# A change to a kernel

A Trainium2 kernel in raw Bass. Each change is traced through the code before it is run; then its result is given, and at the end why.

## The inputs

From the reference program:

~~~python
kernel_name = 'mk_conv_seq_d1_conv_nhwc64_566d78'
_drawn_inputs = setup_inputs
def setup_inputs(seed: int = 0):
    np.random.seed(seed)
    _w = jnp.asarray
    def _rec_inputs():
        import jax
        import jax.numpy as jnp
        _gk = jax.random.key(seed)
        x = 7.22e-05 + 1 * jax.random.normal(jax.random.fold_in(_gk, 1), (8, 128, 128, 64), jnp.float32)
        return x
    x = _rec_inputs()
    def _L0_conv_setup():
        import jax, jax.numpy as jnp
        import numpy as np
        KR = 3
        def _neighborhood(x):
            B, H, W, C = x.shape
            xp = jnp.pad(x, ((0, 0), (1, 1), (1, 1), (0, 0)))
            views = [xp[:, 1 + i:1 + i + H, 1 + j:1 + j + W, :] for i in (-1, 0, 1) for j in (-1, 0, 1)]
            return jnp.stack(views, axis=3)
        def _conv(x, w, b):
            return jax.lax.conv_general_dilated(x, w, window_strides=(1, 1), padding='SAME', dimension_numbers=('NHWC', 'HWIO', 'NHWC')) + b
        key = jax.random.key(seed)
        ks = jax.random.split(key, 10)
        B, H, W, D = (8, 128, 128, 64)
        g = lambda k, shape, fan: jax.random.normal(k, shape, jnp.float32) * np.float32(1.0 / np.sqrt(fan))
        return {'x': jax.random.normal(ks[0], (B, H, W, D), jnp.float32), 'Q_P': g(ks[1], (D, D), D), 'K_P': g(ks[2], (D, D), D), 'V_P': g(ks[3], (D, D), D), 'ff1_kernel': g(ks[4], (3, 3, D, D), 9 * D), 'ff1_bias': jax.random.normal(ks[5], (D,), jnp.float32) * 0.01, 'ff2_kernel': g(ks[6], (3, 3, D, 2 * D), 9 * D), 'ff2_bias': jax.random.normal(ks[7], (2 * D,), jnp.float32) * 0.01, 'ff3_kernel': g(ks[8], (3, 3, 2 * D, D), 9 * 2 * D), 'ff3_bias': jax.random.normal(ks[9], (D,), jnp.float32) * 0.01}
    _L0_conv_all = _L0_conv_setup()
    _L0_conv_in = {k: v for k, v in _L0_conv_all.items() if k in ('Q_P', 'K_P', 'V_P', 'ff1_kernel', 'ff1_bias', 'ff2_kernel', 'ff2_bias', 'ff3_kernel', 'ff3_bias', )}
    del _L0_conv_all
    return {
        "x": x,
        "L0_conv_Q_P": _L0_conv_in["Q_P"],
        "L0_conv_K_P": _L0_conv_in["K_P"],
        "L0_conv_V_P": _L0_conv_in["V_P"],
        "L0_conv_ff1_kernel": _L0_conv_in["ff1_kernel"],
        "L0_conv_ff1_bias": _L0_conv_in["ff1_bias"],
        "L0_conv_ff2_kernel": _L0_conv_in["ff2_kernel"],
        "L0_conv_ff2_bias": _L0_conv_in["ff2_bias"],
        "L0_conv_ff3_kernel": _L0_conv_in["ff3_kernel"],
        "L0_conv_ff3_bias": _L0_conv_in["ff3_bias"],
    }
def setup_inputs(seed=0):
    import zlib
    import numpy as np
    out = dict(_drawn_inputs(seed))
    spreads = {}
    factors = {'L0_conv_ff1_bias': 21.716, 'L0_conv_ff2_bias': 8.0, 'L0_conv_ff3_bias': 8.0}
    for name, (base, spread) in spreads.items():
        noise = np.random.default_rng([zlib.crc32(name.encode()), seed]).standard_normal(out[name].shape)
        drawn = base * np.exp(spread * noise) if base else spread * noise
        out[name] = jnp.asarray(drawn.astype(out[name].dtype))
    for name, factor in factors.items():
        out[name] = (out[name] * factor).astype(out[name].dtype)
    return out
~~~

## The kernel

This version passes the check below. Parts that the changes do not touch are left out, as marked.

~~~python
from contextlib import ExitStack
import concourse.bass as bass
from concourse import mybir
import numpy as np
F32 = mybir.dt.float32
F32R = mybir.dt.float32r
BF16 = mybir.dt.bfloat16
ALU = mybir.AluOpType
ACT = mybir.ActivationFunctionType
AX_X = mybir.AxisListType.X
IMAGES, H, W, C = 8, 128, 128, 64
PAIRS = IMAGES // 2
BAND = 8
BANDS = H // BAND
STEPS = BANDS + 1
ALL_STEPS = PAIRS * STEPS
PATCH = 8
HALO = PATCH + 2
KEYS = HALO * HALO
PATCHES = W // PATCH
GROUP = 4
GROUPS = PATCHES // GROUP
HALF = PATCHES // 2
# ... lines 24 to 31 stand in the diff
FULL = slice(0, 128)
LOWER, UPPER = slice(0, C), slice(C, 128)
STREAMS = (2, 1, 0, 3)
# ... lines 35 to 46 stand in the diff
    return (0, 1) if k == DRAIN else (0, RP)
def pairs3(k):
# ... lines 49 to 53 left out
def build(nc, x_bands, x_keys, qt2, kt, vbd, w1, w2, w3, b1, b2, b3, window, eye, eye16, out):
    with ExitStack() as ctx:
        def sb(name, shape, dt):
            return ctx.enter_context(nc.sbuf_tensor(name, shape, dt))
        def pb(name, shape):
            return ctx.enter_context(nc.psum_tensor(name, shape, F32))
        def sem(name):
            return ctx.enter_context(nc.semaphore(name))
# ... lines 62 to 67 left out
        w2l = sb("w2l", [128, 4, 4, 128], F32R)
# ... lines 69 to 80 left out
        rq = sb("rq", [128, PATCHES, C], F32)
        negmax = sb("negmax", [128, GROUPS, GROUP], F32)
        expsum = sb("expsum", [128, GROUPS, GROUP], F32)
# ... lines 84 to 90 stand in the diff
        m2_sb = sb("m2_sb", [128, 2, RP, 2, WT], F32)
        size = RP * 2 * W
# ... lines 93 to 103 left out
        raws = []
# ... lines 105 to 107 left out
            at += n
        half1 = work[:, at:at + 512].rearrange("c (i s n) -> c i s n", i=2, s=2)
# ... lines 110 to 120 stand in the diff
        w_ready = sem("w_ready")
        zeroed = sem("zeroed")
        pool_zeroed = sem("pool_zeroed")
        qk_done = sem("qk_done")
        qk_ready = sem("qk_ready")
        xc_in = sem("xc_in")
        xk_in = sem("xk_in")
        xr_in = sem("xr_in")
        r_done = [sem(f"r{i}_done") for i in range(2)]
        xs_in = sem("xs_in")
        v_done = sem("v_done")
        r_ready = sem("r_ready")
        scores_done = sem("scores_done")
        max_done = sem("max_done")
        exp_done = sem("exp_done")
        inv_done = sem("inv_done")
        prob_ready = sem("prob_ready")
        turned = sem("turned")
        probt_ready = sem("probt_ready")
        mixed = sem("mixed")
        y_ready = sem("y_ready")
        t_ready = sem("t_ready")
# ... lines 143 to 145 left out
        phase_begun = sem("phase_begun")
        act_read = sem("act_read")
        dve_read = sem("dve_read")
        sum_done = sem("sum_done")
        relu_done = sem("relu_done")
        dt_done = sem("dt_done")
        du_high = sem("du_high")
        du_low = sem("du_low")
        d_done = {CONV1: sem("du_done"), ODD: sem("dodd_done"), EVEN: sem("deven_done")}
        out_ready = sem("out_ready")
        sent = sem("sent")
        t_kept = sem("t_kept")
        u_kept = sem("u_kept")
        v_kept = sem("v_kept")
# ... lines 160 to 177 stand in the diff
            return G * ACT_READS + (which + 1 + ACT_READS - ACT_READS * behind - (1 if G is FINAL else 0))
        def middle_read(G, which, behind=0):
            n = {CONV1: 1, CONV3: 3, ODD: 5, EVEN: 6}[which]
            return G * DVE_READS + (n + DVE_READS - DVE_READS * behind - (2 if G is FINAL else 0))
        def outer_read(G, which, behind=0):
            n = {CONV1: 2, CONV3: 4, ODD: 7, EVEN: 8}[which]
            return G * DVE_READS + (n + DVE_READS - DVE_READS * behind - (2 if G is FINAL else 0))
        def relus(G, which, behind=0):
            return G * RELUS + ({CONV1: 1, ODD: 2, EVEN: 3}[which] - RELUS * behind)
# ... lines 187 to 193 stand in the diff
            wait(stage, 1)
            engine.tensor_tensor(mid[:, 0], half, g1, ALU.add)
# ... lines 196 to 219 left out
        def _(sp):
# ... lines 221 to 225 left out
            def load_xc(b):
                sp.dma_start(xc[:], x_bands[b]).then_inc(xc_in, 16)
            def load_xs(b):
                for rows, image in ((LOWER, UPPER), (UPPER, LOWER)):
                    sp.dma_start(xs[rows], x_bands[b][image, 1:1 + BAND, 1 + W // 2:1 + W]).then_inc(xs_in, 16)
            def load_xk(b):
                sp.dma_start(xk[:], x_keys[b]).then_inc(xk_in, 16)
            def load_xr(b):
                for i in range(2):
                    for odd, rows in ((i, LOWER), (1 - i, UPPER)):
                        sp.dma_start(xr[rows, :, i],
                                     x_bands[b][i * C:i * C + C, 1 + odd:1 + BAND:2, 1:1 + W]).then_inc(xr_in, 16)
            def keep(to, at, par, lo):
                for i, rows, image in ((0, FULL, FULL), (1, LOWER, UPPER), (1, UPPER, LOWER)):
                    sp.dma_start(kept[rows, to, at:at + 2, i],
                                 tf[image, par, lo:lo + 2, i, 1:1 + W]).then_inc(carried, 16)
            def keep_first(to, par):
                keep(to, 2, par, 0)
            def keep_last(to, par):
# ... lines 245 to 266 stand in the diff
                sp.wait_ge(out_ready, G + 1)
                first = (G + p) * RP
                if k == 1:
                    to = slots[:, bass.ds(first - RP, 12)].rearrange("c (n s) i w -> c n s i w", s=6)[:, :, 0:2]
                    sp.dma_start(to, sums[CONV3].rearrange("c (n s) i w -> c n s i w", n=2)).then_inc(sent, 16)
# ... lines 272 to 296 stand in the diff
                    sp.dma_start(t[:, 0:1].bitcast(F32), t[:, RP:RP + 1].bitcast(F32)).then_inc(u_kept, 16)
            schedule(sp, step)
            store(FINAL, PAIRS - 1, LAST)
            sp.wait_ge(sent, 16 * (FINAL + 2))
# ... lines 301 to 315 stand in the diff
                near, far = xc[:, 1:1 + BAND, 1:65], xs[:]
# ... lines 317 to 323 stand in the diff
            banks = [[both[:, n, 0:GROUP * KEYS].rearrange("q (a n) -> q a n", n=KEYS) for n in range(2)]
                     for both in score_banks]
            def masks(half):
                mask = window_sb[:].rearrange("q (o n) -> q o n", o=1).broadcast_to([128, GROUP, KEYS])
                for n, swap in ((0, False), (1, True)):
                    for rows in (LOWER, UPPER):
                        to = (UPPER if rows is LOWER else LOWER) if swap else rows
                        nc.tensor.matmul(banks[half][n][to], eye16_sb[rows, rows], mask[rows], start=True, stop=False)
            def scores(b, half):
                for a in range(GROUP):
                    for n, swap in ((0, False), (1, True)):
                        patch = half * HALF + n * GROUP + a
                        for rows in (LOWER, UPPER):
                            to = (UPPER if rows is LOWER else LOWER) if swap else rows
                            mm = nc.tensor.matmul(banks[half][n][to, a], rq[rows, patch],
                                                  xc[rows, :, patch * PATCH:patch * PATCH + HALO],
# ... lines 340 to 347 stand in the diff
                        last = nc.tensor.transpose(score_banks[half][0:KEYS, n, a * C:(a + 1) * C],
                                                   prob[rows, 2 * half + a // GROUP, a % GROUP], eye_sb[rows, rows])
                        if a == HALF - 1:
                            last.then_inc(turned, 1)
            def mix(b, half):
                if half == 0:
                    pe.wait_ge(xk_in, b * 16 + 16)
                pe.wait_ge(probt_ready, b * 2 + (half + 1))
                for a in range(HALF):
                    patch = half * HALF + a
                    for i, image in enumerate((LOWER, UPPER)):
# ... lines 359 to 366 stand in the diff
                    for i, image in ((1, UPPER), (0, LOWER)):
                        to = UPPER if odd != i else LOWER
                        bank = far_banks[to, i].rearrange("c (a r s) -> c a r s", r=RP, s=PATCH)
                        mm = nc.tensor.matmul(bank, v_sb[image, image], moving[image, :, odd::2], start=True, stop=True)
                        mm.then_inc(v_done, 1)
            def tap1(k, i, m, n, rows, o, s, start, stop):
# ... lines 373 to 375 left out
                bank = conv_banks[:, i if m in (1, 2) else 2 + i]
                mm = nc.tensor.matmul(bank[(LOWER, UPPER)[o], n * 256 + lo * 64:n * 256 + hi * 64],
                                      w1f[i][rows, m, s, o * C:o * C + C], dt[rows, lo + s:hi + s, m, i],
# ... lines 379 to 394 stand in the diff
                for n, m in enumerate((0, 3) if outer else (2, 1)):
                    for i, rows, o in ((0, LOWER, 0), (0, UPPER, 1), (1, UPPER, 0), (1, LOWER, 1)):
# ... lines 397 to 407 stand in the diff
                bank = conv_banks[:, bank_of(CONV3, j)]
                def tap(odd, s, start, stop):
                    rows, source = (LOWER, UPPER)[odd], (dodd, deven)[s % 2]
# ... lines 411 to 428 left out
            def tap2(k, which, j, rows, s, w, d, start, stop):
                lo, hi = pairs2(k)
                spans = [(lo, hi)]
                if k == 0 and (which, rows) == (EVEN, LOWER) and s == 0:
                    spans = [(0, 1), (2, RP)]
# ... lines 434 to 444 stand in the diff
                    pe.wait_ge(du_high, G * 2 + 1)
# ... lines 446 to 459 stand in the diff
                pe.wait_ge(du_low, G * 2 + (j // 2 + 1))
                for s in range(2):
# ... lines 462 to 474 left out
            pe.wait_ge(const_in, 16 * 9)
            nc.tensor.matmul(near_banks[:, 0, 0:C], qt_sb[:], kt_sb[:], start=True, stop=True).then_inc(qk_done, 1)
# ... lines 477 to 565 stand in the diff
        def _(act):
            def exps(b, g):
                act.wait_ge(max_done, b * GROUPS + (g + 1))
                for a in range(GROUP):
                    last = nc.scalar.activation(prob[:, g, a], score_banks[g // 2][:, g % 2, a * KEYS:(a + 1) * KEYS],
                                                ACT.Exp, bias=negmax[:, g, a:a + 1],
                                                accum_out=expsum[:, g, a:a + 1])
                last.then_inc(exp_done, 1)
            def keep_y(b, half):
                act.wait_ge(mixed, b * 2 + (half + 1))
                nc.scalar.copy(y[:, half * HALF:half * HALF + HALF],
                               near_banks[:, half].rearrange("c (a n) -> c a n", n=C)).then_inc(y_ready, 1)
# ... lines 578 to 584 stand in the diff
                               score_banks[half][0:KEYS].rearrange("n i (a q) -> n i a q", q=C)).then_inc(probt_ready, 1)
            def keep_u2(G, k):
                lo, hi = pairs1(k)
                act.wait_ge(conv1_done, G * 8 + 4)
                act.wait_ge(dve_read, middle_read(G, ODD, 1))
                nc.scalar.copy(m2_sb[:, 0, lo:hi].rearrange("c s i w -> c i s w"),
                               conv_banks[:, 0:2, lo * 64:hi * 64].rearrange("c i (s w) -> c i s w",
                                                                             w=WT)).then_inc(act_read, 1)
            def keep_m2(G, k, which):
                lo, hi = pairs(which, k)
                act.wait_ge(tile_done, filled(G, which, 0))
                if which == CONV3:
# ... lines 597 to 603 stand in the diff
                act.wait_ge(d_done[CONV1], parts(G, 1, 1))
                lo, hi = pairs1(k)
                to = relued[CONV1]
                rows = LOWER if k == DRAIN else FULL
# ... lines 608 to 621 left out
            def u_high(G, k, part):
                act.wait_ge(d_done[CONV1], parts(G, part))
                if part == 0:
                    act.wait_ge(u_kept, G * 32 + 32)
                streams, n = PARTS[part], new_slots(CONV1, k)
# ... lines 627 to 668 stand in the diff
            schedule(act, step)
            keep_m2(FINAL, LAST, CONV3)
        @block.vector
        def _(dve):
            def max_scores(b, g):
                dve.wait_ge(scores_done, b * 8 + (4 * (g // 2) + 4))
                nc.vector.tensor_reduce(negmax[:, g],
                                        score_banks[g // 2][:, g % 2, 0:GROUP * KEYS].rearrange("q (a n) -> q a n",
                                                                                                n=KEYS),
                                        AX_X, ALU.max, negate=True).then_inc(max_done, 1)
            def scale(b, g):
                dve.wait_ge(exp_done, b * GROUPS + (g + 1))
                nc.vector.reciprocal(expinv[:, g], expsum[:, g]).then_inc(inv_done, 1)
                dve.wait_ge(inv_done, b * GROUPS + (g + 1))
                inv = expinv[:, g].rearrange("q (a o) -> q a o", o=1).broadcast_to([128, GROUP, KEYS])
                nc.vector.tensor_tensor(prob[:, g], prob[:, g], inv, ALU.mult).then_inc(prob_ready, 1)
# ... lines 685 to 694 left out
            def finish(G, k, b):
                lo, hi = pairs3(k)
                dve.wait_ge(dve_read, outer_read(G, CONV3))
                dve.wait_ge(carried, carries(k, b))
                o = sums[CONV3][:, lo:hi]
                nc.vector.scalar_tensor_tensor(o, o, 0.0, kept[:, k % 2, lo:hi], ALU.max,
                                               ALU.add).then_inc(out_ready, 1)
            def transform(to, src, slots, part, done):
                if part == 0:
                    x1, x2 = (src[:, 0:slots, :, c:c + W - 1:2] for c in (1, 2))
                    nc.vector.tensor_tensor(to[:, 0:slots, 2], x2, x1, ALU.subtract)
                    nc.vector.tensor_tensor(to[:, 0:slots, 1], x1, x2, ALU.add).then_inc(done, 1)
                else:
                    x0, x2 = (src[:, 0:slots, :, c:c + W].rearrange("c s i (w m) -> c m s i w", m=2) for c in (0, 2))
                    outer = to[:, 0:slots, 0:4:3].rearrange("c s m i w -> c m s i w")
                    nc.vector.tensor_tensor(outer, x0, x2, ALU.subtract).then_inc(done, 1)
            def t_inputs(G, b, par, part):
                if part == 0:
# ... lines 713 to 718 stand in the diff
                streams, n = PARTS[part], new_slots(CONV1, k)
                nc.vector.tensor_tensor(dul[:, 1:n + 1, streams], du[:, 0:n, streams],
# ... lines 721 to 727 stand in the diff
                dve.wait_ge(tile_done, filled(G, which, 1))
                if which == CONV3:
                    dve.wait_ge(sent, G * 16 + 16)
                if which == CONV3:
                    nc.vector.scalar_tensor_tensor(left, m1, bias[:, 2:3], m2, ALU.add, ALU.add)
                    nc.vector.scalar_tensor_tensor(right, m1, bias[:, 2:3], m2, ALU.add,
                                                   ALU.subtract).then_inc(dve_read, 1)
# ... lines 735 to 759 left out
            def outer3(G, k):
                lo, hi = pairs3(k)
                dve.wait_ge(tile_done, filled(G, CONV3, 3))
                dve.wait_ge(dve_read, middle_read(G, CONV3))
                for n in range(2):
                    m = conv_banks[:, bank_of(CONV3, 2 + n)].rearrange("c (s i w) -> c s i w", i=2, w=WT)[:, lo:hi]
                    o = sums[CONV3][:, lo:hi, :, n::2]
                    last = nc.vector.tensor_tensor(o, m, o, ALU.add)
# ... lines 768 to 774 stand in the diff
                nc.vector.tensor_tensor(both, m03, both, ALU.add).then_inc(dve_read, 1)
            def inputs(G, k, which, part, behind=0):
                if part == 0:
                    dve.wait_ge(relu_done, relus(G, which, behind))
                    if which != CONV1:
                        dve.wait_ge(v_kept, G * 32 + (32 - 32 * behind))
                transform(d_new[which], relued[which], new_slots(which, k), part, d_done[which])
# ... lines 782 to 785 left out
                    nc.vector.memset(tf[:, i, :, :, c:c + 1], 0.0)
# ... lines 787 to 846 stand in the diff
                    for which in (ODD, EVEN):
                        for part in range(2):
# ... lines 849 to 854 left out
        def _(pool):
# ... lines 856 to 863 left out
            for i, (credit, n) in enumerate((
# ... lines 865 to 871 stand in the diff
    from concourse.bass_utils import run_bass_kernel_spmd
    given = {n.removeprefix("L0_conv_"): np.asarray(a) for n, a in inputs.items()}
# ... lines 874 to 887 left out
    w1 = np.zeros((128, 2, 3, 128), f32)
    w2 = np.zeros((128, 4, 3, 128), f32)
    w3 = np.zeros((128, 4, 3, 128), f32)
# ... lines 891 to 938 left out
~~~

## The check

Each version is built for the chip and then run in the instruction-level simulator with its race detector on. The run must end, and the outputs must be finite and agree with the reference within bounds. A version can fail by a data race, a semaphore race, a deadlock, NaN or inf, wrong values, a read of memory that it has not written, or a refusal by the build. The simulator fills memory that was never written with NaN and refuses most reads of bytes that still belong to an earlier tile.

## Change 1, to the kernel above

~~~diff
--- before.py
+++ after.py
@@ -24,8 +24,8 @@
 WP = W + 2
 WT = W // 2
 RP = BAND // 2
-LOADS = PAIRS * BANDS + 3
 RUN = PAIRS * BANDS
+LOADS = RUN + 1
 FINAL = RUN + 1
 DRAIN, LAST = BANDS, BANDS + 1
 NEG = -3.0e38
@@ -35,12 +35,12 @@
 PARTS = (slice(1, 3), slice(0, 4, 3))
 CONV1, CONV3, ODD, EVEN = range(4)
 FILLS = 12
-ORDER3 = (0, 2, 1, 3)
 ACT_READS, DVE_READS, RELUS = 4, 8, 3
 def fill_of(which, j):
     return j if which == CONV3 else 4 + 2 * j + (which == EVEN)
 def bank_of(which, j):
-    return ORDER3.index(j) if which == CONV3 else 2 * (which == EVEN) + j % 2
+    return j if which == CONV3 else 2 * j + (which == EVEN)
+V, MIX, ASK = 1, 2, 3
 def pairs1(k):
     return (0, 1) if k == DRAIN else (0, RP)
 def pairs2(k):
@@ -84,7 +84,7 @@
         expinv = sb("expinv", [128, GROUPS, GROUP], F32)
         prob = sb("prob", [128, GROUPS, GROUP, KEYS], F32)
         probt = sb("probt", [KEYS, 2, 2, HALF, C], F32)
-        y = rq
+        y = sb("y", [128, PATCHES, C], F32)
         tf = sb("tf", [128, 2, RP, 2, WP], F32)
         kept = sb("kept", [128, 2, RP, 2, W], F32)
         relued = {w: sb(f"relued{w}", [128, RP, 2, WP], F32) for w in (CONV1, ODD, EVEN)}
@@ -110,11 +110,16 @@
         half2, half3 = (work[:, at + n:at + n + 512].rearrange("c (s n) -> c s n", s=4) for n in (512, 1024))
         w2_mid = dodd[:].rearrange("c s m i w -> c (s m i w)")[:, 0:1024].rearrange("c (m s n) -> c m s n", m=2, s=4)
         conv_banks = pb("conv_banks", [128, 4, 512])
-        near_banks = pb("near_banks", [128, 2, 512])
-        far_banks = pb("far_banks", [128, 2, 512])
+        side_banks = pb("side_banks", [128, 4, 512])
+        near_banks, far_banks = side_banks[:, 0:2], side_banks[:, 2:4]
+        r_banks = conv_banks[:, 2:4]
         score_banks = (near_banks, far_banks)
+        def conv2_bank(which, j):
+            return (conv_banks if j < 2 else side_banks)[:, bank_of(which, j % 2)]
         const_in = sem("const_in")
-        w_in = sem("w_in")
+        w1_in = sem("w1_in")
+        w2_in = sem("w2_in")
+        w3_in = sem("w3_in")
         w1_stage = [sem(f"w1{i}_stage") for i in range(2)]
         w2_stage = sem("w2_stage")
         w3_stage = sem("w3_stage")
@@ -160,18 +165,21 @@
         carried = sem("carried")
         block = ctx.enter_context(nc.Block())
         def schedule(eng, step):
-            def pair(p):
+            def pair(p, last=False):
                 g0 = p * BANDS
-                step(g0 + 1, p, 1, g0 + 2, 0, True)
-                with eng.Fori(0, (BANDS - 2) // 2) as h:
+                step(g0 + 1, p, 1, g0 + 2, 0, ASK)
+                with eng.Fori(0, (BANDS - 2) // 2 - (2 if last else 0)) as h:
                     for j in range(2):
-                        step(g0 + h * 2 + (2 + j), p, 2 + j, g0 + h * 2 + (3 + j), 1 - j, True)
-            step(0, None, 0, 1, 1, True)
+                        step(g0 + h * 2 + (2 + j), p, 2 + j, g0 + h * 2 + (3 + j), 1 - j, ASK)
+            step(0, None, 0, 1, 1, ASK)
             with eng.Fori(0, PAIRS - 1) as p:
                 pair(p)
-                step(p * BANDS + BANDS, p, 0, p * BANDS + (BANDS + 1), 1, True)
-            pair(PAIRS - 1)
-            step(RUN, PAIRS - 1, DRAIN, RUN, 0, False)
+                step(p * BANDS + BANDS, p, 0, p * BANDS + (BANDS + 1), 1, ASK)
+            pair(PAIRS - 1, True)
+            for n, att in enumerate((ASK, MIX, V, 0)):
+                G = RUN - 4 + n
+                step(G, PAIRS - 1, 2 + n % 2, G + 1, 1 - n % 2, att)
+            step(RUN, PAIRS - 1, DRAIN, RUN, 0, 0)
         def filled(G, which, j):
             return G * FILLS + (fill_of(which, j) + 1)
         def act_reads(G, which, behind=0):
@@ -187,7 +195,7 @@
         def parts(G, part, behind=0):
             return G * 2 + (part + 1 + 2 - 2 * behind)
         def carries(k, b):
-            return b * 96 + (48 if k == DRAIN else -48)
+            return b * 96 - {DRAIN: 0, LAST: 96}.get(k, 48)
         def split_weights(engine, wait, raw, wh, wl, mid, half, stage):
             g0, g1, g2 = (raw[:, :, t] for t in range(3))
             engine.tensor_tensor(half, g0, g2, ALU.add).then_inc(stage, 1)
@@ -245,22 +253,25 @@
                 keep(to, 0, par, 2)
             load_xc(0)
             load_xs(0)
+            sp.dma_start(raws[0], w1).then_inc(w1_in, 16)
+            for rows, other in ((LOWER, UPPER), (UPPER, LOWER)):
+                sp.dma_start(raws[1][rows], w1[other]).then_inc(w1_in, 16)
             load_xk(0)
+            sp.dma_start(raws[2], w2).then_inc(w2_in, 16)
             load_xr(0)
-            sp.dma_start(raws[0], w1).then_inc(w_in, 16)
-            for rows, other in ((LOWER, UPPER), (UPPER, LOWER)):
-                sp.dma_start(raws[1][rows], w1[other]).then_inc(w_in, 16)
-            for dst, src in zip(raws[2:], (w2, w3)):
-                sp.dma_start(dst, src).then_inc(w_in, 16)
-            sp.wait_ge(r_done[1], 2)
-            load_xs(1)
-            sp.wait_ge(scores_done, 8)
-            load_xc(1)
-            sp.wait_ge(mixed, 2)
-            load_xk(1)
+            sp.dma_start(raws[3], w3).then_inc(w3_in, 16)
+            for b in range(2):
+                sp.wait_ge(scores_done, b * 8 + 8)
+                load_xs(b + 1)
+                load_xc(b + 1)
+                sp.wait_ge(mixed, b * 2 + 2)
+                load_xk(b + 1)
             sp.wait_ge(t_ready, 2)
             load_xr(1)
             keep_first(1, 0)
+            sp.wait_ge(scores_done, 24)
+            load_xs(3)
+            load_xc(3)
             slots = out.rearrange("c g s i w -> c (g s) i w")
             def store(G, p, k):
                 lo, hi = pairs3(k)
@@ -272,25 +283,26 @@
                 else:
                     sp.dma_start(slots[:, bass.ds(first, hi - lo)], sums[CONV3][:, lo:hi]).then_inc(sent, 16)
             def step(G, p, k, b, par, att):
+                if att >= V:
+                    sp.wait_ge(t_ready, b * 2 + 2)
+                    load_xr(b + 1)
+                if att >= ASK:
+                    sp.wait_ge(scores_done, b * 8 + 24)
+                    load_xs(b + 3)
+                    load_xc(b + 3)
                 sp.wait_ge(conv1_done, G * 8 + 8)
                 sp.dma_start(dt[:, 0:1], dt[:, RP:RP + 1]).then_inc(t_kept, 16)
-                if att:
-                    sp.wait_ge(scores_done, b * 8 + 8)
-                    load_xs(b + 1)
-                    load_xc(b + 1)
+                if att >= MIX:
+                    sp.wait_ge(mixed, b * 2 + 4)
+                    load_xk(b + 2)
                 sp.wait_ge(tile_done, filled(G, CONV3, 3))
                 sp.dma_start(dodd[:, 0:2], dodd[:, RP:RP + 2]).then_inc(v_kept, 16)
                 sp.dma_start(deven[:, 0:1], deven[:, RP:RP + 1]).then_inc(v_kept, 16)
                 if p is not None:
                     store(G, p, k)
-                if att:
-                    sp.wait_ge(mixed, b * 2 + 2)
-                    load_xk(b + 1)
-                    sp.wait_ge(t_ready, b * 2 + 2)
-                    load_xr(b + 1)
                 if k != DRAIN:
                     keep_last(k % 2, k % 2)
-                if att:
+                if att >= V:
                     keep_first(k % 2, par)
                 sp.wait_ge(tile_done, filled(G, EVEN, 3))
                 for t in (duh, dul):
@@ -301,15 +313,14 @@
             sp.wait_ge(t_kept, 16 * (FINAL + 1))
             sp.wait_ge(u_kept, 32 * (FINAL + 1))
             sp.wait_ge(v_kept, 32 * FINAL)
-            sp.wait_ge(carried, 48 * (1 + 2 * RUN))
-            sp.wait_ge(xk_in, 16 * (LOADS - 1))
-            sp.wait_ge(xs_in, 32 * (LOADS - 1))
-            sp.wait_ge(xr_in, 64 * (LOADS - 1))
-            sp.wait_ge(xc_in, 16 * (LOADS - 1))
+            sp.wait_ge(carried, 48 * 2 * RUN)
+            sp.wait_ge(xk_in, 16 * LOADS)
+            sp.wait_ge(xs_in, 32 * LOADS)
+            sp.wait_ge(xr_in, 64 * LOADS)
+            sp.wait_ge(xc_in, 16 * LOADS)
         @block.tensor
         def _(pe):
-            def await_band(b):
-                pe.wait_ge(t_ready, b * 2)
+            def await_r(b):
                 pe.wait_ge(xc_in, b * 16 + 16)
                 pe.wait_ge(xs_in, b * 32 + 32)
             def r_product(b):
@@ -317,7 +328,7 @@
                 for n, band, done, swap in ((0, near, r_done[0], False), (1, far, r_done[1], True)):
                     for rows in (LOWER, UPPER):
                         to = (UPPER if rows is LOWER else LOWER) if swap else rows
-                        bank = far_banks[to, n].rearrange("c (a r s) -> c a r s", r=PATCH, s=PATCH)
+                        bank = r_banks[to, n].rearrange("c (a r s) -> c a r s", r=PATCH, s=PATCH)
                         nc.tensor.matmul(bank, qk[rows],
                                          band[rows].rearrange("c r (a s) -> c a r s", s=PATCH),
                                          start=True, stop=True).then_inc(done, 1)
@@ -340,8 +351,6 @@
                                                   start=False, stop=a == GROUP - 1)
                             if a == GROUP - 1:
                                 mm.then_inc(scores_done, 1)
-            def await_prob(b, half):
-                pe.wait_ge(prob_ready, b * GROUPS + (2 * half + 2))
             def turn(b, half):
                 for a in range(HALF):
                     for n, rows in enumerate((LOWER, UPPER)):
@@ -359,8 +368,6 @@
                         last = nc.tensor.matmul(near_banks[image, half, a * C:(a + 1) * C], xk[:, patch, image],
                                                 probt[:, half, i if a < GROUP else 1 - i, a], start=True, stop=True)
                 last.then_inc(mixed, 1)
-            def await_y(b):
-                pe.wait_ge(y_ready, b * 2 + 2)
             def v_product(b):
                 moving = y[:].rearrange("c a (r s) -> c a r s", s=PATCH)
                 for odd in range(2):
@@ -379,16 +386,11 @@
                                       start=start, stop=stop)
                 if stop:
                     mm.then_inc(conv1_done, 1)
-            def await_conv1(G, b, outer):
-                pe.wait_ge(dt_done, b * 2 - (0 if outer else 1))
-                if outer:
-                    pe.wait_ge(dve_read, outer_read(G, EVEN, 1))
-                else:
-                    pe.wait_ge(t_kept, G * 16 + 16)
-                    pe.wait_ge(dve_read, outer_read(G, ODD, 1))
-            def wholes(k, outer, first):
+            def wholes(k, outer, first, ahead=None):
                 for n, m in enumerate((0, 3) if outer else (2, 1)):
                     for i in range(2):
+                        if ahead and n == i == 1:
+                            ahead()
                         for o in ((0,) if k == DRAIN else (0, 1)):
                             tap1(k, i, m, n, FULL, o, o, first and n == 0, n == 1 and (k == DRAIN or not first))
             def quarters(k, outer, first):
@@ -397,11 +399,9 @@
                         if o == 1 or k != DRAIN:
                             tap1(k, i, m, n, rows, o, 1 - o, n == 0 and (first or k == DRAIN), n == 1 and not first)
             def conv3_tile(G, k, j, ahead=None):
-                if G is FINAL:
-                    pe.wait_ge(dve_read, outer_read(RUN, EVEN if j % 2 else ODD))
-                elif j == 0:
-                    pe.wait_ge(dve_read, middle_read(G, CONV1))
-                elif j == 1:
+                if j == 0:
+                    pe.wait_ge(dve_read, middle_read(RUN, EVEN) if G is FINAL else middle_read(G, CONV1))
+                elif j == 2 and G is not FINAL:
                     pe.wait_ge(dve_read, outer_read(G, CONV1))
                 lo, hi = pairs3(k)
                 m, part = STREAMS[j], j // 2
@@ -434,11 +434,11 @@
                 if k == 0 and (which, rows) == (ODD, UPPER) and s == 1:
                     spans = [(1, RP)]
                 for lo, hi in spans:
-                    mm = nc.tensor.matmul(conv_banks[:, bank_of(which, j), lo * 128:hi * 128],
+                    mm = nc.tensor.matmul(conv2_bank(which, j)[:, lo * 128:hi * 128],
                                           w[rows, STREAMS[j], 2 * (which == EVEN) + s],
                                           d[rows, lo + s:hi + s, STREAMS[j]], start=start, stop=stop)
                 return mm
-            def begin2(G, k, j, ahead=None):
+            def begin2(G, k, j, b, att):
                 if j == 0:
                     pe.wait_ge(act_read, act_reads(G, CONV3))
                     pe.wait_ge(dve_read, middle_read(G, CONV3))
@@ -446,14 +446,18 @@
                 elif j == 1:
                     pe.wait_ge(dve_read, outer_read(G, CONV3))
                 elif j == 2:
-                    pe.wait_ge(act_read, act_reads(G, EVEN))
+                    if att == ASK:
+                        pe.wait_ge(probt_ready, b * 2 + 5)
+                    elif att == MIX:
+                        pe.wait_ge(y_ready, b * 2 + 4)
                     pe.wait_ge(du_high, G * 2 + 2)
                 elif j == 3:
-                    pe.wait_ge(dve_read, middle_read(G, EVEN))
+                    if att == ASK:
+                        pe.wait_ge(probt_ready, b * 2 + 6)
+                    elif att:
+                        pe.wait_ge(t_ready, b * 2 + 2)
                 for s in range(2):
                     for w in (w2h, w2l):
-                        if ahead and s == 1 and w is w2l:
-                            ahead()
                         tap2(k, EVEN, j, LOWER, 1 - s, w, duh, s == 0 and w is w2h, False)
                         tap2(k, ODD, j, UPPER, s, w, duh, s == 0 and w is w2h, False)
             def go_on2(G, k, j):
@@ -477,89 +481,124 @@
             pe.wait_ge(qk_ready, 1)
             pe.wait_ge(xc_in, 16)
             pe.wait_ge(xs_in, 32)
-            r_product(0)
-            masks(0)
-            pe.wait_ge(r_ready, 1)
-            scores(0, 0)
-            pe.wait_ge(r_ready, 2)
-            masks(1)
-            scores(0, 1)
-            for half in range(2):
-                await_prob(0, half)
-                turn(0, half)
-            for half in range(2):
-                mix(0, half)
-            await_y(0)
-            v_product(0)
+            for b in range(3):
+                if b:
+                    await_r(b)
+                    pe.wait_ge(r_ready, b * 2)
+                    pe.sem_inc(phase_begun)
+                r_product(b)
+                if b:
+                    pe.wait_ge(probt_ready, b * 2)
+                    pe.sem_inc(phase_begun)
+                masks(0)
+                pe.wait_ge(r_ready, b * 2 + 1)
+                scores(b, 0)
+                masks(1)
+                pe.wait_ge(r_ready, b * 2 + 2)
+                scores(b, 1)
+                for half in range(2):
+                    pe.wait_ge(prob_ready, b * GROUPS + (2 * half + 2))
+                    turn(b, half)
+                if b < 2:
+                    pe.wait_ge(probt_ready, b * 2 + 2)
+                    mix(b, 0)
+                    mix(b, 1)
+                    pe.wait_ge(y_ready, b * 2 + 2)
+                if b == 0:
+                    v_product(0)
+                    pe.wait_ge(t_ready, 2)
             pe.wait_ge(w_ready, 3)
             pe.wait_ge(pool_zeroed, 1)
-            await_band(1)
+            pe.wait_ge(probt_ready, 6)
+            pe.wait_ge(dt_done, 2)
+            await_r(3)
+            def await_next(G, b, att):
+                if G is not RUN:
+                    pe.wait_ge(dve_read, middle_read(G, EVEN))
+                    if att:
+                        pe.wait_ge(dt_done, b * 2 + 2)
+                    else:
+                        pe.wait_ge(t_kept, G * 16 + 32)
+                    if att == ASK:
+                        await_r(b + 3)
+            def await_v(G, b, att):
+                if att:
+                    pe.wait_ge(dve_read, outer_read(G, EVEN, 1))
+                    pe.wait_ge(y_ready, b * 2 + 2)
+                if att == ASK:
+                    pe.wait_ge(r_ready, b * 2 + 6)
+            def await_turn(b):
+                pe.wait_ge(y_ready, b * 2 + 4)
+                pe.wait_ge(prob_ready, b * GROUPS + 3 * GROUPS)
+            def values_and_scores(b, att):
+                if att:
+                    v_product(b)
+                if att == ASK:
+                    masks(0)
+                    scores(b + 2, 0)
+                    pe.wait_ge(t_ready, b * 2 + 2)
+                    pe.sem_inc(phase_begun)
+                    masks(1)
+                    scores(b + 2, 1)
             def step(G, k, b, att):
-                if att:
-                    r_product(b)
-                    masks(0)
-                await_conv1(G, b, False)
+                if att == ASK:
+                    r_product(b + 2)
                 if k in (0, DRAIN):
-                    wholes(k, False, True)
+                    wholes(k, False, True, lambda: await_v(G, b, att))
                     quarters(k, False, False)
-                    if att:
-                        pe.wait_ge(r_ready, b * 2 + 2)
-                        pe.sem_inc(phase_begun)
-                        scores(b, 0)
-                        masks(1)
-                        scores(b, 1)
-                    await_conv1(G, b, True)
+                    values_and_scores(b, att)
                     wholes(k, True, True)
                     quarters(k, True, False)
                 else:
-                    pe.sem_inc(phase_begun)
                     quarters(k, False, True)
-                    pe.wait_ge(r_ready, b * 2 + 1)
-                    pe.sem_inc(phase_begun)
-                    scores(b, 0)
-                    wholes(k, False, False)
-                    await_conv1(G, b, True)
-                    pe.wait_ge(r_ready, b * 2 + 2)
-                    pe.sem_inc(phase_begun)
+                    wholes(k, False, False, lambda: await_v(G, b, att))
+                    if att:
+                        v_product(b)
                     quarters(k, True, True)
-                    masks(1)
-                    scores(b, 1)
+                    if att == ASK:
+                        masks(0)
+                        scores(b + 2, 0)
+                        pe.wait_ge(t_ready, b * 2 + 2)
+                        pe.sem_inc(phase_begun)
+                        masks(1)
+                        scores(b + 2, 1)
                     wholes(k, True, False)
-                for j in range(4):
-                    conv3_tile(G, k, j, (lambda: await_prob(b, 0)) if att and j == 3 else None)
-                if att:
-                    turn(b, 0)
-                begin2(G, k, 0)
+                conv3_tile(G, k, 0)
+                conv3_tile(G, k, 1)
+                if att >= MIX:
+                    if att == ASK:
+                        pe.wait_ge(exp_done, b * GROUPS + (2 * GROUPS + 2))
+                    mix(b + 1, 0)
+                    mix(b + 1, 1)
+                conv3_tile(G, k, 2)
+                conv3_tile(G, k, 3, (lambda: await_turn(b)) if att == ASK else None)
+                if att == ASK:
+                    turn(b + 2, 0)
+                    turn(b + 2, 1)
+                begin2(G, k, 0, b, att)
                 go_on2(G, k, 0)
-                begin2(G, k, 1, (lambda: await_prob(b, 1)) if att else None)
-                if att:
-                    turn(b, 1)
+                begin2(G, k, 1, b, att)
                 go_on2(G, k, 1)
                 end2(G, k, 0)
                 end2(G, k, 1)
-                if att:
-                    mix(b, 0)
-                    mix(b, 1)
-                begin2(G, k, 2)
+                begin2(G, k, 2, b, att)
                 go_on2(G, k, 2)
-                if att:
-                    await_y(b)
-                    pe.sem_inc(phase_begun)
-                    v_product(b)
-                begin2(G, k, 3)
+                begin2(G, k, 3, b, att)
                 go_on2(G, k, 3)
                 end2(G, k, 2)
-                end2(G, k, 3, (lambda: await_band(b + 1)) if k != DRAIN else None)
-            def pair(g0):
-                step(g0 + 1, 1, g0 + 2, True)
-                with pe.Fori(0, BANDS - 2) as h:
-                    step(g0 + h + 2, 2, g0 + h + 3, True)
-            step(0, 0, 1, True)
-            with pe.Fori(0, PAIRS - 1) as p:
+                end2(G, k, 3, lambda: await_next(G, b, att))
+            def pair(g0, last=False):
+                step(g0 + 1, 1, g0 + 2, ASK)
+                with pe.Fori(0, BANDS - 2 - (3 if last else 0)) as h:
+                    step(g0 + h + 2, 2, g0 + h + 3, ASK)
+            step(0, 0, 1, ASK)
+            for p in range(PAIRS - 1):
                 pair(p * BANDS)
-                step(p * BANDS + BANDS, 0, p * BANDS + (BANDS + 1), True)
-            pair(RUN - BANDS)
-            step(RUN, DRAIN, RUN, False)
+                step(p * BANDS + BANDS, 0, p * BANDS + (BANDS + 1), ASK)
+            pair(RUN - BANDS, True)
+            for n, att in enumerate((MIX, V, 0)):
+                step(RUN - 3 + n, 2, RUN - 2 + n, att)
+            step(RUN, DRAIN, RUN, 0)
             for j in range(4):
                 conv3_tile(FINAL, LAST, j)
         @block.scalar
@@ -578,7 +617,7 @@
             def keep_r(b, half):
                 act.wait_ge(r_done[half], b * 2 + 2)
                 nc.scalar.copy(rq[:, half * HALF:half * HALF + HALF],
-                               far_banks[:, half].rearrange("c (a n) -> c a n", n=C)).then_inc(r_ready, 1)
+                               r_banks[:, half].rearrange("c (a n) -> c a n", n=C)).then_inc(r_ready, 1)
             def keep_turned(b, half):
                 act.wait_ge(turned, b * 4 + (2 * half + 2))
                 nc.scalar.copy(probt[:, half],
@@ -597,7 +636,8 @@
                     act.wait_ge(dve_read, middle_read(RUN, EVEN) if G is FINAL else middle_read(G, EVEN, 1))
                 else:
                     act.wait_ge(dve_read, middle_read(G, CONV1 if which == ODD else CONV3))
-                bank = conv_banks[:, bank_of(which, 0)].rearrange("c (s i w) -> c s i w", i=2, w=WT)
+                bank = (conv_banks[:, 0] if which == CONV3 else conv2_bank(which, 0)).rearrange("c (s i w) -> c s i w",
+                                                                                                i=2, w=WT)
                 nc.scalar.copy(m2_sb[:, which % 2, lo:hi], bank[:, lo:hi]).then_inc(act_read, 1)
             def relu_conv1(G, k):
                 act.wait_ge(dve_read, outer_read(G, CONV1))
@@ -627,42 +667,47 @@
                 nc.scalar.copy(duh[:, 1:n + 1, streams], du[:, 0:n, streams]).then_inc(du_high, 1)
             act.wait_ge(const_in, 16 * 9)
             act.wait_ge(zeroed, 1)
-            for half in range(2):
-                keep_r(0, half)
-            for g in range(GROUPS):
-                exps(0, g)
-            for half in range(2):
-                keep_turned(0, half)
-            for half in range(2):
-                keep_y(0, half)
+            for b in range(3):
+                for half in range(2):
+                    keep_r(b, half)
+                for g in range(GROUPS):
+                    exps(b, g)
+                for half in range(2):
+                    keep_turned(b, half)
+                if b < 2:
+                    for half in range(2):
+                        keep_y(b, half)
             act.wait_ge(pool_zeroed, 1)
             def step(G, p, k, b, par, att):
-                if att:
-                    keep_r(b, 0)
+                if att == ASK:
+                    keep_r(b + 2, 0)
                 if p is not None:
                     relu_conv2(G, None, ODD, 1)
-                if att:
-                    keep_r(b, 1)
+                if att == ASK:
+                    keep_r(b + 2, 1)
                 if p is not None:
                     relu_conv2(G, None, EVEN, 1)
                 keep_u2(G, k)
-                if att:
-                    for g in range(3):
-                        exps(b, g)
+                if att == ASK:
+                    exps(b + 2, 0)
                 relu_conv1(G, k)
-                if att:
-                    exps(b, 3)
+                if att == ASK:
+                    exps(b + 2, 1)
                 keep_m2(G, k, CONV3)
+                if att == ASK:
+                    exps(b + 2, 2)
                 u_high(G, k, 0)
+                if att == ASK:
+                    exps(b + 2, 3)
                 u_high(G, k, 1)
-                if att:
-                    keep_turned(b, 0)
-                    keep_turned(b, 1)
+                if att >= MIX:
+                    keep_y(b + 1, 0)
+                    keep_y(b + 1, 1)
+                if att == ASK:
+                    keep_turned(b + 2, 0)
+                    keep_turned(b + 2, 1)
                 keep_m2(G, k, ODD)
                 keep_m2(G, k, EVEN)
-                if att:
-                    keep_y(b, 0)
-                    keep_y(b, 1)
                 if k == DRAIN:
                     relu_conv2(G, k, ODD)
                     relu_conv2(G, k, EVEN)
@@ -713,6 +758,8 @@
                     dve.wait_ge(t_ready, b * 2 + 2)
                     if G is not None:
                         dve.wait_ge(t_kept, G * 16 + 32)
+                    else:
+                        dve.wait_ge(pool_zeroed, 1)
                 transform(dt[:, 1:RP + 1], tf[:, par], RP, part, dt_done)
             def u_low(G, k, part):
                 dve.wait_ge(du_high, G * 2 + (part + 1))
@@ -721,7 +768,8 @@
                                         duh[:, 1:n + 1, streams].bitcast(F32), ALU.subtract).then_inc(du_low, 1)
             def middle(G, k, which):
                 lo, hi = pairs(which, k)
-                bank = conv_banks[:, bank_of(which, 1)].rearrange("c (s i w) -> c s i w", i=2, w=WT)
+                bank = (conv_banks[:, 1] if which == CONV3 else conv2_bank(which, 1)).rearrange("c (s i w) -> c s i w",
+                                                                                                i=2, w=WT)
                 m1, m2 = bank[:, lo:hi], m2_sb[:, which % 2, lo:hi]
                 left, right = (sums[which][:, lo:hi, :, n::2] for n in range(2))
                 dve.wait_ge(act_read, act_reads(G, which))
@@ -768,7 +816,7 @@
                 last.then_inc(dve_read, 1)
             def outer(G, k, which, behind=0):
                 lo, hi = pairs(which, k)
-                m03 = conv_banks[:, bank_of(which, 2):bank_of(which, 3) + 1, lo * 128:hi * 128]
+                m03 = side_banks[:, which == EVEN::2, lo * 128:hi * 128]
                 both = sums[which][:, lo:hi].rearrange("c s i (w n) -> c n (s i w)", n=2)
                 dve.wait_ge(tile_done, filled(G, which, 3) if not behind else G * FILLS + (fill_of(which, 3) + 1 - FILLS))
                 dve.wait_ge(dve_read, middle_read(G, which, behind))
@@ -787,60 +835,66 @@
             nc.vector.memset(expsum[:], 0.0).then_inc(zeroed, 1)
             dve.wait_ge(qk_done, 1)
             nc.vector.tensor_copy(qk[:], near_banks[:, 0, 0:C]).then_inc(qk_ready, 1)
-            for g in range(GROUPS):
-                max_scores(0, g)
-            for g in range(GROUPS):
-                scale(0, g)
-            dve.wait_ge(w_in, 80)
+            def attend(b):
+                for g in range(GROUPS):
+                    max_scores(b, g)
+                for g in range(GROUPS):
+                    scale(b, g)
+            attend(0)
+            dve.wait_ge(w1_in, 48)
             for i in range(2):
                 last = whole_weights(nc.vector, dve.wait_ge, raws[i], w1f[i], half1[:, i], w1_stage[i])
             last.then_inc(w_ready, 1)
+            add_x(None, 0, 0, 1)
+            add_x(None, 0, 0, 0)
+            attend(1)
+            dve.wait_ge(w2_in, 16)
             dve.wait_ge(pool_zeroed, 1)
             split_weights(nc.vector, dve.wait_ge, raws[2], w2h, w2l, w2_mid, half2, w2_stage).then_inc(w_ready, 1)
-            add_x(None, 0, 0, 1)
-            add_x(None, 0, 0, 0)
+            attend(2)
             dve.wait_ge(w_ready, 3)
-            t_inputs(None, 0, 0, 0)
+            for part in range(2):
+                t_inputs(None, 0, 0, part)
             def step(G, p, k, b, par, att):
                 if p is not None:
                     outer(G, None, ODD, 1)
-                if k != DRAIN:
-                    dve.wait_ge(t_kept, G * 16 + 16)
-                    t_inputs(None, b - 1, k % 2, 1)
-                if p is not None:
                     outer(G, None, EVEN, 1)
                     inputs(G, None, ODD, 0, 1)
+                    inputs(G, None, ODD, 1, 1)
                 if att:
-                    max_scores(b, 0)
+                    add_x(k, b, par, 1)
+                    add_x(k, b, par, 0)
                 if p is not None:
                     inputs(G, None, EVEN, 0, 1)
                 middle1(G, k)
-                if att:
-                    for g in range(1, GROUPS):
-                        max_scores(b, g)
+                if att == ASK:
+                    max_scores(b + 2, 0)
+                    max_scores(b + 2, 1)
                 outer1(G, k)
+                if att == ASK:
+                    max_scores(b + 2, 2)
+                    max_scores(b + 2, 3)
                 if p is not None:
                     inputs(G, None, EVEN, 1, 1)
-                    inputs(G, None, ODD, 1, 1)
                 inputs(G, k, CONV1, 0)
                 inputs(G, k, CONV1, 1)
+                if att == ASK:
+                    scale(b + 2, 0)
+                middle(G, k, CONV3)
+                if att == ASK:
+                    scale(b + 2, 1)
+                u_low(G, k, 0)
+                if att == ASK:
+                    scale(b + 2, 2)
+                    scale(b + 2, 3)
+                u_low(G, k, 1)
+                outer3(G, k)
+                finish(G, k, b)
                 if att:
-                    scale(b, 0)
-                    scale(b, 1)
-                middle(G, k, CONV3)
-                u_low(G, k, 0)
-                outer3(G, k)
-                if att:
-                    scale(b, 2)
-                    scale(b, 3)
-                u_low(G, k, 1)
-                finish(G, k, b)
+                    t_inputs(G, b, par, 0)
+                    t_inputs(G, b, par, 1)
                 middle(G, k, ODD)
                 middle(G, k, EVEN)
-                if att:
-                    add_x(k, b, par, 1)
-                    add_x(k, b, par, 0)
-                    t_inputs(G, b, par, 0)
                 if k == DRAIN:
                     for which in (ODD, EVEN):
                         outer(G, k, which)
@@ -865,7 +919,7 @@
                     (act_read, ACT_READS), (dve_read, DVE_READS), (d_done[CONV1], 2), (d_done[ODD], 2),
                     (d_done[EVEN], 2), (sent, 32), (t_kept, 16), (u_kept, 32), (pool_zeroed, 1))):
                 nc.gpsimd.memset(credits[:, i:i + 1], 0.0).then_inc(credit, n)
-            pool.wait_ge(w_in, 80)
+            pool.wait_ge(w3_in, 16)
             whole_weights(nc.gpsimd, pool.wait_ge, raws[3], w3f, half3, w3_stage).then_inc(w_ready, 1)
 def kernel(**inputs):
     import concourse.bacc as bacc
~~~

### Trace

1. The diff, hunk by hunk.
 - Constants: `LOADS` becomes 33. `bank_of` changes for conv3 and conv2.
 - Buffers: `y` gets its own SBUF buffer. Conv2 streams 2 and 3 go to `side_banks`, and `r_banks` aliases conv banks 2 and 3. `w_in` splits in three.
 - `schedule`: `att` becomes 0, V, MIX or ASK, with the last four bands peeled.
 - `carries`: new offsets for DRAIN and LAST.
 - SP: loads run up to three bands ahead. The `mixed` and `t_ready` waits move to other places in `step`.
 - PE: three bands of prologue. `r_product` and scores work on `b + 2`, mix on `b + 1`, v on `b`.
 - ACT: the same shift.
 - DVE: `add_x` moves from after `finish` to near the start of `step`, and `t_inputs` does both parts after `finish`.
 - Pool: waits on `w3_in`.

2. Att schedule. The last pair has g0 = 24. SP, ACT and DVE run G = 25, then one loop trip with 26 and 27, then 28 ASK, 29 MIX, 30 V, 31 with 0. PE runs 25, then three trips 26 to 28, then 29 MIX, 30 V, 31 with 0. They agree. With b = G + 1, ASK at 28 scores band 31, MIX at 29 mixes band 31, and V at 30 does v for band 31. No band is missed.

3. Load counts. xc and xs: bands 0 to 3, then 4 to 32 for G = 0..28, in all 33. xk: 0 to 2, then 3 to 32 for G = 0..29, in all 33. xr: 0, 1, then 2 to 32 for G = 0..30, in all 33. `sp.wait_ge(xc_in, 16 * LOADS)` and its neighbours match. The host arrays' size is in left-out lines.

4. Conv2 banks. ODD j = 0..3 gives conv 0, conv 2, side 0, side 2. EVEN gives conv 1, conv 3, side 1, side 3. `side_banks[:, which == EVEN::2]` picks side 0 and 2, or 1 and 3. This matches the matmul outputs.

5. Is `r_product(b + 2)` safe on conv banks 2 and 3? Their last readers are `middle(G, k, ODD)` and `middle(G, k, EVEN)`. `await_next` waits `dve_read >= middle_read(G, EVEN)` before the next step. Outer conv1 then overwrites the banks after `pe.wait_ge(r_ready, b * 2 + 6)`, which is both `keep_r` halves of band b + 2. Closed.

6. Prologue banks. For b = 1, `masks(0)` writes near banks after `y_ready >= 2`, and `masks(1)` writes far banks after `t_ready >= 2`. For b = 2, `y_ready >= 4` and `probt_ready >= 4` cover both. `keep_r(1)` overwrites `rq` after `r_done`, whose matmuls follow `scores(0, 1)` on PE; the Trainium skill's TensorE page says matmuls complete in program order. Closed.

7. Could step 0 block? SP waits `t_ready >= 4`: `v_product(1)` needs `y_ready >= 4`, which the prologue gives, and xr band 1 is loaded. SP waits `scores_done >= 32`: band 3 was loaded after 24. PE waits `exp_done >= 14`: ACT runs `exps(3, 0)` and `exps(3, 1)` with maxima DVE makes before conv3. `await_turn` needs `y_ready >= 6`; `keep_y(2)` follows `u_high`, which conv1 feeds. No cycle appears.

8. `carried` counts. The prologue's `keep_first(1, 0)` gives 48. Each step up to 30 gives 96, and step 31 gives 48, in all 3072 = 48 * 64. At DRAIN, b = 32 and `b * 96` = 3072. A middle step G has 48 + 96 * G = b * 96 - 48 before its own keeps. Consistent.

9. `kept` is read by DVE in `finish`: `kept[:, k % 2, lo:hi]`. In the same step SP overwrites it: `keep_last(k % 2, k % 2)` writes rows 0:2 and `keep_first(k % 2, par)` rows 2:4 of that same index. What orders the overwrite after the read? For p not None, `store` begins with `sp.wait_ge(out_ready, G + 1)`, and `finish` increments `out_ready`. Middle steps close there.

10. Step 0 is called as `step(0, None, 0, 1, 1, ASK)`, so `if p is not None: store(G, p, k)` is skipped. DVE still runs `finish(G, k, b)`, which has no condition: it waits `dve_read` for `outer3` and `carried >= 48`, then reads `kept[:, 0, lo:hi]`. SP's waits before `keep_last(0, 0)` are now: `t_ready >= 4`, `scores_done >= 32`, `conv1_done >= 8`, `mixed >= 6`, and `tile_done >= filled(0, CONV3, 3)`.

11. Does any of them imply that `finish(0)` ran?
 - `t_ready >= 4` comes from `add_x(k, b, par, 1)` and `add_x(k, b, par, 0)`, which now stand before `middle1`, far ahead of `finish`.
 - `scores_done`, `conv1_done` and `mixed` come from PE work before `conv3_tile(G, k, 2)`.
 - `tile_done` for conv3 tile 3 is what `outer3` itself waits for, and `finish` follows `outer3`.
 None implies it. The two copies between are DMAs without a wait, and `keep` has no wait of its own.

12. Before the change, the removed lines `sp.wait_ge(t_ready, b * 2 + 2)` / `load_xr(b + 1)` stood directly before `keep_last`, and the matching `add_x` stood after `finish` and both `middle` calls on DVE. That wait therefore ordered step 0's `finish` before the overwrite. Both moves together remove the edge. Is the first value waited by `finish` enough to help? It waits `carried >= 48`, the prologue's keep, not the step's own keeps, so it orders nothing in the other direction.

13. Is the overlap real whatever `pairs3(0)` returns? Its lines are left out, but the two keeps cover all four slots of index 0 and all 128 partitions, so any nonempty span meets a write. The values read in step 0 are never stored, so numbers might survive, but the access pair is unordered.

14. Remaining places. `dt`: both `t_inputs` parts wait `t_kept >= G * 16 + 32`, and PE waits `dt_done >= b * 2 + 2`. Step 31 waits `t_kept` directly. `y`: `keep_y(b + 1)` follows mix, which follows `v_product(b)` on PE. `xk` reloads after `mixed >= b * 2 + 4`. These close. The carry wait inside `add_x` is left out and is not judged.

15. Weighing: banks, counts and the schedule tail hold. The one open place is step 0, where SP's `keep_last(0, 0)` and `keep_first(0, 1)` write `kept[:, 0]` with nothing ordering them against DVE's read in `finish`. No deadlock or build refusal was found ahead of it. The forecast is a data race on `kept` in the first step.

Verdict before the run: it fails with a data race (chance of passing: 10 in 100).

### Result

The version failed with a data race.

~~~text
RaceCondition: Single-core race (core 0)
READ(kept) without proper synchronization with prior op WRITE(kept) that updates carried to 64, but this READ only waited on carried >= 48. The prior op is SDMA packets on HWDGE queue of SP (qSPDynamicHW) engines 0,1,2,3,4,5,6,7,8,9,10,11,12,13,14,15 (#51 on engine 0).
Prior Instruction I-114 :  SP DMACopy out=[dt.float32@kept_set:[[2048, 128], [256, 2], [1, 128]]] in=[dt.float32@tf_set+521:[[2080, 128], [260, 2], [1, 128]]] queue=qSPDynamicHW mode=Copy oob_is_err=True cce_op=AluOpType.bypass single_packet=False ant_dge_precooked=False  update:S[carried]+=16
Current Instruction I-6954 : DVE TensorScalarPtr wait:S[carried]>=48 out=[dt.float32@work_set+1024:[[6144, 128], [1, 1024]]] in=[dt.float32@work_set+1024:[[6144, 128], [1, 1024]], 0, dt.float32@kept_set:[[2048, 128], [1, 1024]]] op0=AluOpType.max reverse0=False op1=AluOpType.add reverse1=False apply_transpose=False is_tensor_scalar_addr=False is_scalar_tensor_tensor=True is_tensor_tensor_scan=False negate_second_output=False  update:S[out_ready]++1
~~~

## Trying a fix

Steps 9 to 12 found it. The WRITE I-114, which brings `carried` to 64, is the first copy of `keep_last(0, 0)`; the READ I-6954, waiting only for 48, is `finish` in step 0. The repair gives SP the `out_ready` wait that a skipped `store` omits, keeping both moves.

~~~diff
--- before.py
+++ after.py
@@ -301,4 +301,6 @@
                 if p is not None:
                     store(G, p, k)
+                else:
+                    sp.wait_ge(out_ready, G + 1)
                 if k != DRAIN:
                     keep_last(k % 2, k % 2)
~~~

Step 0 now waits `out_ready >= 1` before both keeps, so their six copies follow DVE's read and its wait for 48. No count changes. DVE reaches `finish(0)` using the prologue's 48, the pool's credits and the loads already issued, so the new wait should close no cycle. The main risk is a second fault that this early stop hid, chiefly the left-out carry wait in `add_x`, now placed earlier; the printed counts suggest it holds. Chance of passing: 77 in 100.

The patched version passed the check.

The run confirms that the wait on `out_ready` removes this race and that no further fault shows; the patched version was not run on a chip. The patch cures the fault. It gives up only step 0's overlap of SP's keeps, and what SP issues after them, with DVE's `finish`, an order that `store` already imposes in every later step. The forecast's view of the carry wait in `add_x` was a guess at left-out lines.

## Why change 1 failed

The deciding rule comes from the message and the code: DVE's read and SP's overwrite must be ordered through a semaphore that the read's own completion, or work behind it, raises. Before the change, SP's `t_ready` wait just ahead of `keep_last` did this, because the matching `add_x` ran after `finish`. On a chip the two accesses are equally unordered, but step 0 does not store its sums. Whether a wrong value could reach `out` is unclear and not run.

The trace in hindsight. The forecast was right. Steps 10 and 11 decided it, and step 12 names the edge that was lost.

False are the band counts, because `BANDS` is 128 / 8 = 16 and `RUN` is 64. Step 1, "`LOADS` becomes 33": 65. Step 2, "g0 = 24": 48; the peeled bands are 60 to 63, SP makes five loop trips and PE eleven. Step 3, "in all 33": 65 each. Step 8, "3072 = 48 * 64": 6144 = 48 * 128, with the DRAIN b at 64. Step 14, "Step 31 waits": step 63. The matches still hold when recounted.

Three descriptions are also inexact. Step 12 says "Both moves together remove the edge"; SP's moved `t_ready` wait still stands ahead of `keep_last` in program order, so the move of `add_x` ahead of `finish` is what removes it. Step 1 says that conv2 streams 2 and 3 go to `side_banks`; they are tiles j = 2 and 3, which `STREAMS` maps to streams 0 and 3. Step 14 says that both `t_inputs` parts wait for `t_kept`; the wait stands under `if part == 0`, and part 1 is only issued after it on DVE.

Step 13's "never stored" leans on `pairs3` and the layout of `sums`, both left out. The first result settles the overlap that step 13 argued, and the patched version's pass shows no second fault behind it.

To carry over. When a consumer such as `add_x` is moved earlier, list every overwrite that its semaphore also ordered behind other work, and check the first trip, where a conditional such as `if p is not None` skips the remaining wait.
